# A change to a kernel

A Trainium2 kernel in Tile for eight cores. Each change is traced through the code before it is run; then its result is given, and at the end why.

## The inputs

From the reference program:

~~~python
kernel_name = 'mk_adj_preln_d2_adj_r2_1636cf'
~~~

The reference program's inputs, by name, type and shape, before any split over the cores:

~~~text
x: bfloat16 [4096, 128]
adj: bfloat16 [4096, 4096]
L0_gnn_embed: bfloat16 [128, 128]
L0_gnn_layer: bfloat16 [256, 128]
L0_gnn_embed_bias: bfloat16 [128]
L0_gnn_layer_bias: bfloat16 [128]
L1_gnn_weight: bfloat16 [128, 128]
L1_gnn_bias: bfloat16 [128]
~~~

## The kernel

This version passes the check below.

~~~python
import contextlib
import ml_dtypes
import numpy as np
import concourse.bass as bass
from concourse import mybir
F32 = mybir.dt.float32
BF16 = mybir.dt.bfloat16
U16 = mybir.dt.uint16
I32 = mybir.dt.int32
U32 = mybir.dt.uint32
AF = mybir.ActivationFunctionType
OP = mybir.AluOpType
AX = mybir.AxisListType
GROUPS = [list(range(8))]
LN_EPS = 1e-5
EPS = 1e-7
MAX_TANH = float(np.float32(1.0 - 1e-6))
MAX_TANH2 = float(np.float32(np.float64(np.float32(1.0 - 1e-6)) ** 2))
STEP = 640.0
BIG = 262144.0
SIGN = 32768.0
TINY = 1e-30
NEG_MIN = float(np.finfo(np.float32).min)
def input_shard_spec():
    c8 = ("core_a", "core_b", "hbm")
    return {"x": (c8, None), "adj": (c8, None)}
def bq(ap, n=128):
    return ap.unsqueeze(2).to_broadcast([128, 4, n])
def bf2(ap):
    return ap.unsqueeze(1).to_broadcast([128, 2, 4])
def bf(ap):
    return ap.unsqueeze(1).to_broadcast([128, 4, ap.shape[-1]])
def kernel(tc, ins, outs):
    nc = tc.nc
    V, S, G, T = nc.vector, nc.scalar, nc.gpsimd, nc.tensor
    x, adj = ins["x"], ins["adj"]
    out = outs[0]
    bf16 = ml_dtypes.bfloat16
    ident_np = np.eye(128, dtype=np.float32)
    tri_np = np.triu(np.full((128, 128), STEP, np.float32), 1) + BIG * ident_np
    const_d = nc.inline_tensor(np.concatenate([ident_np, tri_np], axis=1).astype(bf16), name="const_mats")
    p = np.arange(128)
    digit_np = np.where(p[:, None] // 16 == np.arange(8)[None, :], (p % 16 + 1)[:, None], 0)
    before_np = (p[:, None] < p[None, :]).astype(np.float32)
    limit_np = np.tile(np.repeat([32, 64, 96, 224, 384], 4), (128, 1))
    packed = np.stack([np.where(p < 96, 1, 3), np.where(p < 96, 2, 3), 4 + p // 32], axis=1)
    slot_np = (packed[:, :, None] == np.arange(8)).astype(np.float32).reshape(128, 24)
    const2_np = np.concatenate([digit_np, before_np, np.ones((128, 128)), limit_np, slot_np], axis=1)
    rows = [np.arange(1, 385), np.arange(129, 225), np.arange(1, 33), np.arange(1, 97), np.arange(33, 65)] + [np.arange(1, 33)] * 4
    count_np = np.concatenate(rows)
    count_d = nc.inline_tensor(np.tile(count_np, (128, 1)).astype(np.uint16), name="const_count")
    const2_d = nc.inline_tensor(const2_np.astype(np.float32).astype(bf16), name="const_rank")
    tab = nc.dram_tensor("pool_table", [4097, 128], BF16)
    with contextlib.ExitStack() as st:
        pool = st.enter_context(tc.sbuf_pool(name="sb", bufs=1))
        rot = st.enter_context(tc.sbuf_pool(name="rot", bufs=3))
        mkp = st.enter_context(tc.sbuf_pool(name="mkp", bufs=8))
        ps = st.enter_context(tc.psum_pool(name="ps", bufs=1))
        def sb(name, shape, dt=F32):
            return pool.tile(shape, dt, name=name)
        xs = sb("xs", [128, 4, 128], BF16)
        nc.sync.dma_start(out=xs[:], in_=x[:, :].rearrange("(p q) f -> p q f", q=4))
        cm = sb("cm", [128, 256], BF16)
        nc.scalar.dma_start(out=cm[:], in_=const_d[:, :])
        ident, tri = cm[:, 0:128], cm[:, 128:256]
        we = sb("we", [128, 128], BF16)
        nc.scalar.dma_start(out=we[:], in_=ins["L0_gnn_embed"][:, :])
        b1 = sb("b1", [128, 128], BF16)
        G.dma_start(out=b1[:], in_=ins["L0_gnn_embed_bias"][:].partition_broadcast(128))
        an = [pool.tile([128, 4, 512], BF16, tag=f"an{c}", name=f"an{c}") for c in range(8)]
        adjr = adj[:, :].rearrange("(p q) j -> p q j", q=4)
        for c in range(8):
            nc.sync.dma_start(out=an[c][:], in_=adjr[:, :, c * 512 : (c + 1) * 512])
        wl = sb("wl", [128, 2, 128], BF16)
        b2 = sb("b2", [128, 128], BF16)
        b3 = sb("b3", [128, 1], BF16)
        wg = sb("wg", [128, 128], BF16)
        cm2 = sb("cm2", [128, 308], BF16)
        digit, before, ones2 = cm2[:, 0:8], cm2[:, 8:136], cm2[:, 136:264]
        limit, slot = cm2[:, 264:284], cm2[:, 284:308]
        count = sb("count", [128, 768], U16)
        ones16 = sb("ones16", [128, 16], BF16)
        V.memset(ones16[:], 1.0)
        ones = ones16[:, 0:1]
        ex = sb("ex", [128, 4])
        V.memset(ex[:], -0.5)
        nbig = sb("nbig", [128, 1])
        V.memset(nbig[:], -(BIG - SIGN))
        nsign = sb("nsign", [128, 1])
        V.memset(nsign[:], -SIGN)
        epsc = sb("epsc", [128, 1])
        V.memset(epsc[:], LN_EPS)
        zrow = sb("zrow", [1, 128], BF16)
        V.memset(zrow[:], 0.0)
        accw = sb("accw", [128, 1024], BF16)
        accd = sb("accd", [128, 512], BF16)
        V.memset(accw[:], 0.0)
        V.memset(accd[:], 0.0)
        at = sb("at", [128, 32, 512], BF16)
        w16 = sb("w16", [128, 32, 512], U16)
        uid = [0]
        def sc(shape=(128, 4)):
            uid[0] += 1
            return pool.tile(list(shape), F32, name=f"sc{uid[0]}")
        def tt(in0, in1, op, shape=(128, 4)):
            o = sc(shape)
            V.tensor_tensor(out=o[:], in0=in0, in1=in1, op=op)
            return o
        def ts(in0, s1, op0, s2=None, op1=None):
            o = sc()
            if op1 is None:
                V.tensor_scalar(out=o[:], in0=in0, scalar1=s1, scalar2=None, op0=op0)
            else:
                V.tensor_scalar(out=o[:], in0=in0, scalar1=s1, scalar2=s2, op0=op0, op1=op1)
            return o
        def stt(in0, s, in1, op0, op1):
            o = sc()
            V.scalar_tensor_tensor(out=o[:], in0=in0, scalar=s, in1=in1, op0=op0, op1=op1)
            return o
        def rowstats(src, mv, q):
            st6 = sc((128, 6))
            V.bn_stats(out=st6[:], in_=src)
            V.bn_aggr(out=mv[:, q], in_=st6[:])
        def rowstats4(srcs, mv):
            st6 = sc((128, 4, 6))
            for q in range(4):
                V.bn_stats(out=st6[:, q], in_=srcs[q])
            for q in range(4):
                V.bn_aggr(out=mv[:, q], in_=st6[:, q])
        def gather(tags, name, srcs):
            dsts = [pool.tile([128, 8, 256], BF16, tag=tags[k], name=f"{name}_{k}") for k in range(2)]
            with tc.collective(replica_groups=GROUPS, shared_outs=[d[:] for d in dsts], sems=2) as cc:
                incs = [
                    cc.remote_dma_broadcast_einops(dsts[k][:], srcs[k][:].rearrange("p q f -> p (q f)"), remote_sem=cc.sems[k], repeat="R p f -> S p R f")
                    for k in range(2)
                ]
                for k in range(2):
                    cc.wait_inc(cc.sems[k], incs[k], acquire=[dsts[k][:]])
            return dsts
        half_tiles = [4 * r + q for half in range(2) for r in range(8) for q in (2 * half, 2 * half + 1)]
        def block(gs, t):
            r, q = divmod(t, 4)
            return gs[q // 2][:, r, (q % 2) * 128 : (q % 2 + 1) * 128]
        def bias_col(w, b, name):
            junk = pool.tile([128, 128], F32, tag="jk", name=name + "_j")
            col = sb(name + "_c", [128, 1])
            V.scalar_tensor_tensor(out=junk[:], in0=w, scalar=1.0, in1=b[:], op0=OP.mult, op1=OP.mult, accum_out=col[:])
            colb = sb(name + "_cb", [128, 1], BF16)
            V.tensor_copy(out=colb[:], in_=col[:])
            return colb
        def sumsq(b, name):
            junk = pool.tile([128, 128], F32, tag="jk", name=name + "_j")
            col = sb(name, [128, 1])
            V.scalar_tensor_tensor(out=junk[:], in0=b[:], scalar=1.0, in1=b[:], op0=OP.mult, op1=OP.mult, accum_out=col[:])
            colp = sb(name + "p", [128, 1])
            V.tensor_scalar(out=colp[:], in0=col[:], scalar1=1.0, scalar2=None, op0=OP.add)
            return col, colp
        def root(src, power):
            lg = sc()
            S.activation(lg[:], src, AF.Ln)
            res = []
            for pw in power:
                o = sc()
                S.activation(o[:], lg[:], AF.Exp, scale=pw)
                res.append(o)
            return res
        def decay(v):
            e = sc()
            S.activation(e[:], v, AF.Exp, scale=-2.0)
            return e
        def bias_cols(y2, y2p, name):
            a1 = sb(name, [128, 1])
            V.tensor_scalar(out=a1[:], in0=y2[:], scalar1=-2.0, scalar2=2.0, op0=OP.mult, op1=OP.add)
            return y2, y2p, a1
        def mob_pre(rgg, gb, cols):
            rg2 = stt(gb, 2.0, rgg[:], OP.mult, OP.mult)
            a0 = ts(rg2[:], cols[1][:], OP.add)
            a2 = ts(rg2[:], -1.0, OP.mult, cols[1][:], OP.add)
            return rg2, a0, a2
        def mob(E, rgg, pre, cols, norm=False):
            rg2, a0, a2 = pre
            y2, y2p, a1 = cols
            t = tt(a2[:], E[:], OP.mult)
            u = ts(E[:], -1.0, OP.mult, 1.0, OP.add)
            e1 = ts(E[:], 1.0, OP.add)
            dp = stt(t[:], a1[:], E[:], OP.add, OP.mult)
            ug2 = tt(u[:], rg2[:], OP.mult)
            ec = stt(e1[:], EPS, e1[:], OP.mult, OP.mult)
            D = tt(dp[:], a0[:], OP.add)
            if norm:
                z = stt(e1[:], y2[:], ug2[:], OP.mult, OP.add)
                uu = tt(u[:], u[:], OP.mult)
            else:
                zz = stt(e1[:], y2p[:], ug2[:], OP.mult, OP.add)
                ur = tt(u[:], rgg[:], OP.mult)
            dc = tt(D[:], ec[:], OP.max)
            if norm:
                qe = tt(z[:], e1[:], OP.mult)
            else:
                urz = tt(ur[:], zz[:], OP.mult)
            rd = sc()
            V.reciprocal(rd[:], dc[:])
            w2 = None
            if norm:
                qq = tt(qe[:], uu[:], OP.add)
                be = stt(E[:], 4.0, rd[:], OP.mult, OP.mult)
                r2 = tt(rd[:], rd[:], OP.mult)
                qd = tt(qq[:], D[:], OP.mult)
                zz = stt(e1[:], y2p[:], ug2[:], OP.mult, OP.add)
                w2 = tt(qd[:], r2[:], OP.mult)
                ur = tt(u[:], rgg[:], OP.mult)
                low = ts(w2[:], EPS * EPS, OP.max)
                clw = ts(w2[:], EPS * EPS, OP.max, MAX_TANH2, OP.min)
                urz = tt(ur[:], zz[:], OP.mult)
                w2 = (low, clw)
            else:
                be = stt(E[:], 4.0, rd[:], OP.mult, OP.mult)
            al = tt(urz[:], rd[:], OP.mult)
            return al, be, w2
        tr_count = [0]
        def at_tr(n, _=None):
            r, u = divmod(n, 2)
            tag = "tp" if tr_count[0] % 5 in (0, 3) else "xr"
            tr_count[0] += 1
            tpa = ps.tile([128, 1024], BF16, tag=tag, bufs=2 if tag == "tp" else 3, name="tpa")
            for v in range(2):
                for q in range(4):
                    src = an[r][:, q].rearrange("p (k s) -> p s k", s=4)[:, 2 * u + v]
                    T.transpose(tpa[:, v * 512 + q * 128 : v * 512 + (q + 1) * 128], src, ident)
            return tpa
        def at_ev(n, tpa, eng):
            dst = at[:, 2 * n : 2 * n + 2].rearrange("p t i -> p (t i)")
            if eng == "a":
                S.copy(dst, tpa[:])
            else:
                V.tensor_copy(out=dst, in_=tpa[:])
        smc = ps.tile([128, 256], F32, tag="sm", bufs=1, name="smc")
        cnt = smc[:, 16:144].rearrange("p (q t) -> p q t", q=4)
        mks = {}
        def mask(r):
            mk = mkp.tile([128, 4, 512], BF16, name="mk")
            V.tensor_scalar(
                out=mk[:].rearrange("p t i -> p (t i)"),
                in0=at[:, 4 * r : 4 * r + 4].rearrange("p t i -> p (t i)"),
                scalar1=0.0, scalar2=None, op0=OP.not_equal,
            )
            mks[r] = mk
        xrs = {}
        def rank_mm(t, tag="xr"):
            mk = mks[t // 4]
            xr = ps.tile([128, 512], F32, tag=tag, bufs=3 if tag == "xr" else 1, name="xr")
            T.matmul(xr[:], lhsT=tri, rhs=mk[:, t % 4], start=True, stop=True)
            for q in range(4):
                n = min(16, 32 - t)
                T.matmul(cnt[:, q, t : t + n], lhsT=mk[:, t % 4, q * 128 : (q + 1) * 128], rhs=ones16[:, 0:n], start=True, stop=True)
            xrs[t] = xr
        def rank_ev(t, eng):
            xr = xrs.pop(t)
            if eng == "a":
                S.activation(w16[:, t], xr[:], AF.Relu, bias=nbig[:])
            else:
                V.tensor_scalar(out=w16[:, t], in0=xr[:], scalar1=BIG - SIGN, scalar2=0.0, op0=OP.subtract, op1=OP.max)
        m1 = {}
        def first_mask(r, eng=None, lo=0, hi=4):
            if r not in m1:
                m1[r] = pool.tile([128, 4, 512], BF16, tag=f"an{r}", name=f"m1_{r}")
            src, dst = w16[:, 4 * r : 4 * r + 4], m1[r][:]
            if eng is S:
                for v in range(lo, hi, 2):
                    sq = pool.tile([128, 1024], BF16, tag="t1", name="sq")
                    S.activation(sq[:].rearrange("p (t i) -> p t i", t=2), src[:, v : v + 2], AF.Square, bias=nsign[:])
                    S.activation(dst[:, v : v + 2], sq[:].rearrange("p (t i) -> p t i", t=2), AF.Relu, bias=1.0, scale=-1.0)
            elif eng is None:
                V.tensor_scalar(
                    out=dst[:, lo:hi].rearrange("p t i -> p (t i)"), in0=src[:, lo:hi].rearrange("p t i -> p (t i)"),
                    scalar1=SIGN, scalar2=None, op0=OP.is_equal,
                )
            else:
                for v in range(lo, hi):
                    eng.tensor_scalar(out=dst[:, v], in0=src[:, v], scalar1=SIGN, scalar2=None, op0=OP.is_equal)
        cds_ps = []
        def codes(t):
            if not cds_ps:
                for k in range(2):
                    cds_ps.append(ps.tile([128, 2, 256], F32, tag="tp", bufs=2, name=f"cd{k}"))
            r, qj = divmod(t, 4)
            for q in range(4):
                n = min(32, 8 * (8 - r))
                dst = cds_ps[q // 2][:, q % 2].rearrange("p (o s) -> p o s", s=4)[:, 8 * r : 8 * r + n, qj]
                T.matmul(dst, lhsT=w16[:, t, q * 128 : (q + 1) * 128].bitcast(BF16), rhs=cm2[:, 0:n], start=True, stop=True)
        queue = list(range(32))
        order = []
        def fill_mm(k=1, tag="xr"):
            for _ in range(k):
                if queue:
                    t = queue.pop(0)
                    rank_mm(t, tag)
                    order.append(t)
        pending_codes = []
        def fill_ev(eng):
            if order:
                t = order.pop(0)
                rank_ev(t, eng)
                pending_codes.append(t)
        def fill_codes(keep=2):
            while len(pending_codes) > keep:
                codes(pending_codes.pop(0))
        PE, ACT, DVE = mybir.EngineType.PE, mybir.EngineType.Activation, mybir.EngineType.DVE
        with tc.manual_schedule(engines={PE, ACT, DVE, mybir.EngineType.Pool}):
            S.preload_act_table_set("natural_log_exp_and_others")
            h = sb("h", [128, 4, 128], BF16)
            sqj = sb("sqj", [128, 4, 128])
            mv, s2u, gg, rs, rs2 = sc((128, 4, 2)), sc(), sc(), sc(), sc()
            rowstats4([xs[:, q] for q in range(4)], mv)
            for q in range(4):
                V.tensor_scalar(out=h[:, q], in0=xs[:, q], scalar1=mv[:, q, 0:1], scalar2=0.0, op0=OP.subtract, op1=OP.max)
                S.activation(sqj[:, q], h[:, q], AF.Square, accum_out=s2u[:, q : q + 1])
            vpe = ts(mv[:, :, 1], LN_EPS, OP.add)
            G.tensor_tensor(out=rs[:], in0=vpe[:], in1=ex[:], op=OP.pow)
            tp = ps.tile([128, 512], BF16, tag="acc", bufs=1, name="tp")
            for q in range(4):
                T.transpose(tp[:, q * 128 : (q + 1) * 128], h[:, q], ident)
            hT = pool.tile([128, 512], BF16, tag="hT", name="hT")
            V.tensor_copy(out=hT[:], in_=tp[:])
            V.reciprocal(rs2[:], vpe[:])
            junk = ps.tile([128, 512], F32, tag="acc", bufs=1, name="junk")
            def keep_warm(k):
                for _ in range(k):
                    T.matmul(junk[:, 0:256], lhsT=ident, rhs=cm[:, 0:256], start=True, stop=True)
            g = ps.tile([128, 4, 128], F32, tag="w", bufs=1, name="g")
            for q in range(4):
                T.matmul(g[:, q], lhsT=hT[:, q * 128 : (q + 1) * 128], rhs=we[:], start=True, stop=True)
            ta0 = at_tr(0)
            ta1 = at_tr(1)
            s2h = tt(s2u[:], rs2[:], OP.mult)
            lo = ts(s2h[:], EPS * EPS, OP.max)
            cl = ts(s2h[:], EPS * EPS, OP.max, MAX_TANH2, OP.min)
            l1, l2 = sc(), sc()
            (rn,) = root(lo[:], (-0.5,))
            S.activation(l2[:], cl[:], AF.Ln, bias=1.0, scale=-1.0)
            n = stt(rn[:], 1.0 / MAX_TANH, cl[:], OP.max, OP.mult)
            for q in range(4):
                S.activation(sqj[:, q], g[:, q], AF.Square, accum_out=gg[:, q : q + 1])
                if q == 1:
                    S.activation(l1[:], n[:], AF.Ln, bias=1.0)
            eb = bias_col(we[:], b1, "eb")
            ycols = bias_cols(*sumsq(b1, "y1"), "y1a")
            for q in range(4):
                T.matmul(smc[:, q : q + 1], lhsT=hT[:, q * 128 : (q + 1) * 128], rhs=eb[:], start=True, stop=True)
            ta2 = at_tr(2)
            keep_warm(3)
            ggc = ts(gg[:], TINY, OP.max)
            rtg, rgg = root(ggc[:], (0.5, -0.5))
            kr = tt(rn[:], rs[:], OP.mult)
            ta = stt(l2[:], -0.5, l1[:], OP.mult, OP.add)
            tk = tt(ta[:], kr[:], OP.mult)
            ta3 = at_tr(3)
            keep_warm(3)
            nv = tt(tk[:], rtg[:], OP.mult)
            eg = decay(nv[:])
            at_ev(0, ta0, "a")
            at_ev(1, ta1, "a")
            pre = mob_pre(rgg, smc[:, 0:4], ycols)
            ta4 = at_tr(4)
            keep_warm(8)
            ta5 = at_tr(5)
            keep_warm(8)
            ta6 = at_tr(6)
            keep_warm(8)
            al, be, (low, clw) = mob(eg, rgg, pre, ycols, norm=True)
            l1w, l2w = sc(), sc()
            t1 = pool.tile([128, 4, 128], F32, tag="t1", name="t1")
            t2 = pool.tile([128, 4, 128], F32, tag="t2", name="t2")
            lgw, rnw = sc(), sc()
            for q in (0, 1):
                S.activation(t2[:, q], b1[:], AF.Copy, scale=be[:, q : q + 1])
            S.activation(lgw[:], low[:], AF.Ln)
            S.activation(l2w[:], clw[:], AF.Ln, bias=1.0, scale=-1.0)
            S.activation(rnw[:], lgw[:], AF.Exp, scale=-0.5)
            for q in (2, 3):
                S.activation(t2[:, q], b1[:], AF.Copy, scale=be[:, q : q + 1])
            for q in range(4):
                V.scalar_tensor_tensor(out=t1[:, q], in0=g[:, q], scalar=al[:, q : q + 1], in1=t2[:, q], op0=OP.mult, op1=OP.add)
                if q == 1:
                    nw = stt(rnw[:], 1.0 / MAX_TANH, clw[:], OP.max, OP.mult)
            S.activation(l1w[:], nw[:], AF.Ln, bias=1.0)
            tw = stt(l2w[:], -0.5, l1w[:], OP.mult, OP.add)
            rl = tt(rnw[:], tw[:], OP.mult)
            v0 = [pool.tile([128, 2, 128], BF16, tag=f"v0_{k}", name=f"v0_{k}") for k in range(2)]
            for q in range(4):
                if q % 2:
                    S.activation(v0[q // 2][:, q % 2], t1[:, q], AF.Copy, scale=rl[:, q : q + 1])
                else:
                    V.tensor_scalar(out=v0[q // 2][:, q % 2], in0=t1[:, q], scalar1=rl[:, q : q + 1], scalar2=None, op0=OP.mult)
            g0 = gather(("ga0", "ga1"), "g0", v0)
            G.dma_start(out=wl[:], in_=ins["L0_gnn_layer"][:, :].rearrange("(c k) f -> k c f", c=2))
            G.dma_start(out=b2[:], in_=ins["L0_gnn_layer_bias"][:].partition_broadcast(128))
            G.dma_start(out=b3[:], in_=ins["L1_gnn_bias"][:].unsqueeze(1))
            G.dma_start(out=cm2[:], in_=const2_d[:, :])
            G.dma_start(out=wg[:], in_=ins["L1_gnn_weight"][:, :])
            G.dma_start(out=count[:], in_=count_d[:, :])
            G.dma_start(out=tab[0:1, :], in_=zrow[:])
            mt = ps.tile([128, 512], F32, tag="acc", bufs=1, name="mt")
            ahead = [2, 3, 4, 5, 6]
            tas = dict(zip(ahead, (ta2, ta3, ta4, ta5, ta6)))
            waiting = [8, 10, 7, 12, 9, 14, 11, 13, 15]
            steps = ahead + waiting
            for k, n in enumerate(steps[:10]):
                at_ev(n, tas.pop(n), "a" if k % 5 in (1, 3) else "v")
                if waiting:
                    m = waiting.pop(0)
                    tas[m] = at_tr(m)
            hq1 = sb("hq1", [128, 4, 128])
            ss1 = sc()
            rest = steps[10:]
            for k, t in enumerate(half_tiles):
                T.matmul(mt[:], lhsT=block(g0, t), rhs=at[:, t], start=(k == 0), stop=(k == 31))
                if k in (1, 4, 7, 10) and rest:
                    n = rest.pop(0)
                    at_ev(n, tas.pop(n), "a" if len(rest) % 2 else "v")
                if k == 12:
                    l1b = bias_col(wl[:, 0], b2, "l1b")
                    l2b = bias_col(wl[:, 1], b2, "l2b")
                    zcols = bias_cols(*sumsq(b2, "y2"), "y2a")
                    for r in range(8):
                        mask(r)
                if k == 14:
                    for q in range(4):
                        T.matmul(smc[:, 4 + q : 5 + q], lhsT=hT[:, q * 128 : (q + 1) * 128], rhs=l1b[:], start=True, stop=True)
                    hq1p = ps.tile([128, 4, 128], F32, tag="w", bufs=1, name="hq1p")
                    for q in range(4):
                        T.matmul(hq1p[:, q], lhsT=hT[:, q * 128 : (q + 1) * 128], rhs=wl[:, 0], start=True, stop=True)
                    for q in range(4):
                        S.activation(hq1[:, q], hq1p[:, q], AF.Copy, scale=rs[:, q : q + 1])
                if k in (16, 18, 20, 22, 24, 26):
                    fill_mm()
                    fill_ev("a")
            fill_mm(2)
            gl1 = tt(smc[:, 4:8], rs[:], OP.mult)
            mT = pool.tile([128, 512], BF16, tag="mT", name="mT")
            msq = pool.tile([128, 512], BF16, tag="msq", name="msq")
            S.activation(msq[:], mt[:], AF.Square)
            S.copy(mT[:], mt[:])
            junk = ps.tile([128, 512], F32, tag="acc", bufs=1, name="junk2")
            fill_ev("a")
            for q in range(4):
                T.matmul(smc[:, 8 + q : 9 + q], lhsT=msq[:, q * 128 : (q + 1) * 128], rhs=ones, start=True, stop=True)
            mc = ts(smc[:, 8:12], TINY, OP.max)
            fill_ev("v")
            rootm, rm = root(mc[:], (0.5, -0.5))
            mq = ps.tile([128, 4, 128], F32, tag="w", bufs=1, name="mq")
            for q in range(4):
                T.matmul(mq[:, q], lhsT=mT[:, q * 128 : (q + 1) * 128], rhs=wl[:, 1], start=True, stop=True)
            for q in range(4):
                T.matmul(smc[:, 12 + q : 13 + q], lhsT=mT[:, q * 128 : (q + 1) * 128], rhs=l2b[:], start=True, stop=True)
            gbm = sc()
            V.tensor_copy(out=gbm[:], in_=smc[:, 12:16])
            fill_mm(3)
            keep_warm(4)
            em = decay(rootm[:])
            fill_ev("a")
            fill_mm(1)
            keep_warm(4)
            fill_ev("a")
            fill_mm(1)
            keep_warm(9)
            t1 = pool.tile([128, 4, 128], F32, tag="t1", name="t1b")
            t2 = pool.tile([128, 4, 128], F32, tag="t2", name="t2b")
            qv = sb("qv", [128, 4, 128])
            gg2 = sc()
            def qvec(q):
                V.scalar_tensor_tensor(out=qv[:, q], in0=mq[:, q], scalar=ram[:, q : q + 1], in1=hq1[:, q], op0=OP.mult, op1=OP.add)
            e1m = ts(em[:], 1.0, OP.add)
            um = ts(em[:], -1.0, OP.mult, 1.0, OP.add)
            rem = sc()
            V.reciprocal(rem[:], e1m[:])
            urm = tt(um[:], rm[:], OP.mult)
            thm = tt(um[:], rem[:], OP.mult)
            ram = tt(urm[:], rem[:], OP.mult)
            th2 = tt(thm[:], thm[:], OP.mult)
            qvec(0)
            nc2 = tt(th2[:], s2h[:], OP.add)
            gb2 = tt(gbm[:], ram[:], OP.mult)
            loc = ts(nc2[:], EPS * EPS, OP.max)
            clc = ts(nc2[:], EPS * EPS, OP.max, MAX_TANH2, OP.min)
            l1c, l2c, lgc, rnc = sc(), sc(), sc(), sc()
            S.activation(lgc[:], loc[:], AF.Ln)
            S.activation(l2c[:], clc[:], AF.Ln, bias=1.0, scale=-1.0)
            S.activation(rnc[:], lgc[:], AF.Exp, scale=-0.5)
            qvec(1)
            qvec(2)
            for q in (0, 1):
                S.activation(t2[:, q], qv[:, q], AF.Square, accum_out=gg2[:, q : q + 1])
            ncl = stt(rnc[:], 1.0 / MAX_TANH, clc[:], OP.max, OP.mult)
            S.activation(l1c[:], ncl[:], AF.Ln, bias=1.0)
            fill_ev("a")
            qvec(3)
            for q in (2, 3):
                V.scalar_tensor_tensor(out=t1[:, q], in0=qv[:, q], scalar=1.0, in1=qv[:, q], op0=OP.mult, op1=OP.mult, accum_out=gg2[:, q : q + 1])
            tcn = stt(l2c[:], -0.5, l1c[:], OP.mult, OP.add)
            ggq = ts(gg2[:], TINY, OP.max)
            rtq, rgq = root(ggq[:], (0.5, -0.5))
            tkc = tt(tcn[:], rnc[:], OP.mult)
            gb2 = tt(gb2[:], gl1[:], OP.add)
            nv2 = tt(tkc[:], rtq[:], OP.mult)
            eq = decay(nv2[:])
            pre2 = mob_pre(rgq, gb2[:], zcols)
            alz, bez, _ = mob(eq, rgq, pre2, zcols)
            for k in range(10):
                fill_mm()
                fill_ev("a")
                if k >= 2:
                    fill_codes(len(pending_codes) - 2)
            x1 = sb("x1", [128, 4, 128])
            h1 = [pool.tile([128, 2, 128], BF16, tag=f"v0_{k}", name=f"h1_{k}") for k in range(2)]
            mv1 = sc((128, 4, 2))
            G.tensor_scalar(out=t1[:, 3], in0=b2[:], scalar1=bez[:, 3:4], scalar2=None, op0=OP.mult)
            G.tensor_tensor(out=t1[:, 3], in0=t1[:, 3], in1=xs[:, 3], op=OP.add)
            for q in range(3):
                V.scalar_tensor_tensor(out=t1[:, q], in0=b2[:], scalar=bez[:, q : q + 1], in1=xs[:, q], op0=OP.mult, op1=OP.add)
            for q in range(4):
                V.scalar_tensor_tensor(out=x1[:, q], in0=qv[:, q], scalar=alz[:, q : q + 1], in1=t1[:, q], op0=OP.mult, op1=OP.add)
            rowstats4([x1[:, q] for q in range(4)], mv1)
            lg1, rs1 = sc(), sc()
            S.activation(lg1[:], mv1[:, :, 1], AF.Ln, bias=epsc[:])
            S.activation(rs1[:], lg1[:], AF.Exp, scale=-0.5)
            for q in (0, 2):
                V.tensor_scalar(out=t1[:, q], in0=x1[:, q], scalar1=mv1[:, q, 0:1], scalar2=0.0, op0=OP.subtract, op1=OP.max)
            nmr = stt(mv1[:, :, 0], -1.0, rs1[:], OP.mult, OP.mult)
            for q in (0, 2):
                V.tensor_scalar(out=h1[q // 2][:, q % 2], in0=t1[:, q], scalar1=rs1[:, q : q + 1], scalar2=None, op0=OP.mult)
                S.activation(h1[q // 2][:, q % 2 + 1], x1[:, q + 1], AF.Relu, bias=nmr[:, q + 1 : q + 2], scale=rs1[:, q + 1 : q + 2])
            g1 = gather(("gb0", "gb1"), "g1", h1)
            k = 0
            while queue or order:
                fill_mm()
                fill_ev("v" if k % 2 else "a")
                k += 1
                if queue:
                    fill_codes()
            ut = ps.tile([128, 512], F32, tag="acc", bufs=1, name="ut")
            for k, t in enumerate(half_tiles):
                T.matmul(ut[:], lhsT=block(g1, t), rhs=at[:, t], start=(k == 0), stop=(k == 31))
                if k in (3, 5, 7):
                    fill_codes((7 - k) // 2)
            cds = pool.tile([128, 4, 256], F32, tag="cds", name="cds")
            S.activation(cds[:, 0:2], cds_ps[0][:], AF.Copy, scale=-(2.0**122))
            S.activation(cds[:, 2:4], cds_ps[1][:], AF.Copy, scale=-(2.0**122))
            cmx = sb("cmx", [128, 4, 32])
            V.tensor_copy(out=cmx[:], in_=cnt)
            some = sb("some", [128, 4, 32])
            for r in (4, 5):
                first_mask(r, G)
            deg, nonempty = sc(), sc()
            mx1 = sc((128, 1))
            V.tensor_scalar(out=some[:], in0=cmx[:], scalar1=1.0, scalar2=None, op0=OP.min)
            V.tensor_reduce(out=deg[:], in_=cmx[:], axis=AX.X, op=OP.add)
            V.tensor_reduce(out=nonempty[:], in_=some[:], axis=AX.X, op=OP.add)
            V.tensor_reduce(out=mx1[:], in_=cmx[:], axis=AX.XY, op=OP.max)
            b3f = sb("b3f", [128, 1])
            V.tensor_copy(out=b3f[:], in_=b3[:])
            degb = ts(deg[:], 0.0, OP.is_equal, NEG_MIN, OP.mult)
            for r in range(4):
                first_mask(r)
            x1d = sb("x1d", [128, 4, 128])
            G.tensor_tensor(out=x1d[:], in0=x1[:], in1=bq(degb[:]), op=OP.add)
            mx8 = sb("mx8", [128, 32])
            ix8 = sb("ix8", [128, 32], U32)
            for q in range(4):
                V.max(out=mx8[:, q * 8 : q * 8 + 8], in_=cds[:, q])
            for q in range(4):
                V.max_index(out=ix8[:, q * 8 : q * 8 + 8], in_max=mx8[:, q * 8 : q * 8 + 8], in_values=cds[:, q])
            mi = sb("mi", [128, 32], I32)
            V.tensor_copy(out=mi[:], in_=mx8[:])
            ix3 = sb("ix3", [128, 32], U32)
            V.tensor_scalar(out=ix3[:], in0=ix8[:], scalar1=3, scalar2=None, op0=OP.bitwise_and)
            base = sb("base", [128, 32])
            V.tensor_scalar(out=base[:], in0=ix8[:], scalar1=16.0, scalar2=-3.0, op0=OP.mult, op1=OP.add)
            dg = sb("dg", [128, 5, 32], I32)
            for k in range(5):
                V.tensor_scalar(out=dg[:, k], in0=mi[:], scalar1=5 * k, scalar2=31, op0=OP.logical_shift_right, op1=OP.bitwise_and)
            V.scalar_tensor_tensor(out=base[:], in0=ix3[:], scalar=-15.0, in1=base[:], op0=OP.mult, op1=OP.add)
            cand = sb("cand", [128, 5, 32])
            V.scalar_tensor_tensor(out=cand[:], in0=dg[:], scalar=4.0, in1=base[:].unsqueeze(1).to_broadcast([128, 5, 32]), op0=OP.mult, op1=OP.add)
            V.scalar_tensor_tensor(out=cand[:], in0=dg[:], scalar=0.0, in1=cand[:], op0=OP.is_gt, op1=OP.mult)
            J = sb("J", [128, 4, 8])
            for q in range(4):
                V.max(out=J[:, q], in_=cand[:, :, q * 8 : q * 8 + 8])
            has = sb("has", [128, 4, 8])
            V.tensor_scalar(out=has[:], in0=J[:], scalar1=0.0, scalar2=None, op0=OP.is_gt)
            ind = sb("ind", [128, 5, 4], BF16)
            V.tensor_copy(out=ind[:, 0], in_=has[:, :, 4])
            for k in range(4):
                V.tensor_tensor(out=ind[:, k + 1], in0=has[:, :, 3 - k], in1=has[:, :, 4 - k], op=OP.subtract)
            jh = sb("jh", [128, 4, 2, 8], BF16)
            V.tensor_copy(out=jh[:, :, 0], in_=J[:])
            V.tensor_tensor(out=jh[:, :, 1], in0=J[:], in1=jh[:, :, 0], op=OP.subtract)
            pos = smc[:, 144:164]
            indf = ind[:].rearrange("p c q -> p (c q)")
            T.matmul(pos, lhsT=before, rhs=indf, start=True, stop=False)
            for k in range(19):
                T.matmul(smc[:, 145 + k : 164], lhsT=ones2, rhs=indf[:, k : k + 1].to_broadcast([128, 19 - k]), start=False, stop=(k == 18))
            later = tt(deg[:], nonempty[:], OP.subtract)
            found = sc()
            V.tensor_reduce(out=found[:], in_=has[:], axis=AX.X, op=OP.add)
            pp = sc((128, 20))
            V.scalar_tensor_tensor(out=pp[:], in0=pos, scalar=1.0, in1=indf, op0=OP.add, op1=OP.mult)
            pe = sc()
            V.tensor_reduce(out=pe[:], in_=pp[:].rearrange("p (c q) -> p q c", c=5), axis=AX.X, op=OP.add)
            X = sb("X", [128, 4, 768], BF16)
            for q in range(4):
                V.tensor_scalar(out=X[:, q], in0=count[:], scalar1=pe[:, q : q + 1], scalar2=None, op0=OP.is_equal)
            fl = sb("fl", [128, 29])
            V.tensor_tensor(out=fl[:, 9:29], in0=pp[:], in1=limit, op=OP.is_gt)
            V.tensor_tensor(out=fl[:, 0:4], in0=found[:], in1=later[:], op=OP.not_equal)
            V.tensor_scalar(out=fl[:, 4:8], in0=mx8[:].rearrange("p (q k) -> p q k", q=4)[:, :, 0], scalar1=float(2**24), scalar2=None, op0=OP.is_ge)
            V.tensor_scalar(out=fl[:, 8:9], in0=mx1[:], scalar1=6.0, scalar2=None, op0=OP.is_gt)
            f1b = sb("f1b", [128, 1], BF16)
            V.tensor_reduce(out=f1b[:], in_=fl[:], axis=AX.X, op=OP.max)
            first_mask(6)
            uT = pool.tile([128, 512], BF16, tag="mT", name="uT")
            pT = pool.tile([128, 512], BF16, tag="msq", name="pT")
            pr = [sb(f"pr{k}", [128, 256], BF16) for k in range(2)]
            prw = pool.tile([128, 512], BF16, tag="hT", name="prw")
            zps, pts = [], []
            for hf in range(2):
                hs = slice(hf * 256, (hf + 1) * 256)
                S.copy(uT[:, hs], ut[:, hs])
                zp = ps.tile([128, 256], F32, tag="w" if hf == 0 else "xr", bufs=1 if hf == 0 else 3, name="zp")
                T.matmul(zp[:], lhsT=wg[:], rhs=uT[:, hs], start=True, stop=True)
                zps.append(zp)
            for hf in range(2):
                hs = slice(hf * 256, (hf + 1) * 256)
                S.activation(pT[:, hs], zps[hf][:], AF.Relu, bias=b3f[:])
                pt = ps.tile([128, 256], BF16, tag="xr", bufs=3, name="pt")
                for q in range(2):
                    T.transpose(pt[:, q * 128 : (q + 1) * 128], pT[:, hf * 256 + q * 128 : hf * 256 + (q + 1) * 128], ident)
                pts.append(pt)
            for hf in range(2):
                S.copy(pr[hf][:], pts[hf][:])
            for hf in range(2):
                S.copy(prw[:, hf * 256 : (hf + 1) * 256], pr[hf][:])
            table = tab[1:4097, :].rearrange("(R p q) f -> p R (q f)", R=8, q=4)
            g2 = [pool.tile([128, 8, 256], BF16, tag=f"ga{k}", name=f"g2_{k}") for k in range(2)]
            with tc.collective(replica_groups=GROUPS, shared_outs=[g2[0][:], table, g2[1][:]], sems=3) as cc:
                incs = []
                for dst, src, sem in ((g2[0][:], pr[0][:], 0), (table, prw[:], 1), (g2[1][:], pr[1][:], 2)):
                    incs.append(cc.remote_dma_broadcast_einops(dst, src, remote_sem=cc.sems[sem], repeat="R p f -> S p R f"))
                for dst, sem in ((g2[0][:], 0), (table, 1), (g2[1][:], 2)):
                    cc.wait_inc(cc.sems[sem], incs[sem], acquire=[dst])
            XT = sb("XT", [128, 3, 512], BF16)
            xtp = [ps.tile([128, 512], BF16, tag="xr", bufs=3, name="xtp") for _ in range(3)]
            for q in range(4):
                for e in range(3):
                    T.transpose(xtp[e][:, q * 128 : (q + 1) * 128], X[:, q, e * 128 : (e + 1) * 128], ident)
            for e in range(3):
                S.copy(XT[:, e], xtp[e][:])
            pk = ps.tile([128, 6, 16], F32, tag="w", bufs=1, name="pk")
            for e in range(6):
                for q in range(4):
                    T.matmul(pk[:, e], lhsT=X[:, q, e * 128 : (e + 1) * 128], rhs=jh[:, q].rearrange("p a k -> p (a k)"), start=(q == 0), stop=(q == 3))
            T.matmul(smc[:, 244:245], lhsT=ones2, rhs=f1b[:], start=True, stop=True)
            first_mask(7)
            jcs = sc((128, 6, 16))
            V.tensor_copy(out=jcs[:], in_=pk[:])
            okb = sc((128, 1))
            V.tensor_scalar(out=okb[:], in0=smc[:, 244:245], scalar1=0.0, scalar2=None, op0=OP.is_equal)
            V.tensor_tensor(out=jcs[:, :, 0:8], in0=jcs[:, :, 0:8], in1=jcs[:, :, 8:16], op=OP.add)
            idxc = sb("idxc", [128, 3, 2], I32)
            idxp = sb("idxp", [128, 3], I32)
            jsel = sc((128, 3, 8))
            jsum = sc((128, 3))
            V.scalar_tensor_tensor(out=jsel[:], in0=jcs[:, 3:6, 0:8], scalar=okb[:], in1=slot.rearrange("p (a k) -> p a k", a=3), op0=OP.mult, op1=OP.mult)
            V.tensor_reduce(out=jsum[:], in_=jsel[:], axis=AX.X, op=OP.add)
            V.tensor_copy(out=idxp[:], in_=jsum[:])
            V.tensor_scalar(out=idxc[:], in0=jcs[:, 0:3, 0:2], scalar1=okb[:], scalar2=None, op0=OP.mult)
            nok = sc((128, 1))
            V.tensor_scalar(out=nok[:], in0=okb[:], scalar1=-1.0, scalar2=1.0, op0=OP.mult, op1=OP.add)
            mx1b = sb("mx1b", [128, 1], BF16)
            V.tensor_tensor(out=mx1b[:], in0=mx1[:], in1=nok[:], op=OP.mult)
            def fetch(name, idx):
                dst = sb(name, [128, 128], BF16)
                G.indirect_dma_start(out=dst[:], out_offset=None, in_=tab[:, :], in_offset=bass.IndirectOffsetOnAxis(ap=idx, axis=0))
                return dst
            f7 = fetch("f7", idxp[:, 2:3])
            f5 = fetch("f5", idxp[:, 0:1])
            f6 = fetch("f6", idxp[:, 1:2])
            f0 = fetch("f0", idxc[:, 0, 0:1])
            f4 = fetch("f4", idxc[:, 0, 1:2])
            f1 = fetch("f1", idxc[:, 1, 0:1])
            f2 = fetch("f2", idxc[:, 2, 0:1])
            def first_mm(t, tag, bufs):
                w = ps.tile([128, 512], F32, tag=tag, bufs=bufs, name="pw")
                r, q = divmod(t, 4)
                T.matmul(w[:], lhsT=g2[q // 2][:, r, (q % 2) * 128 : (q % 2 + 1) * 128], rhs=m1[r][:, q], start=True, stop=True)
                return w
            def direct(w):
                V.tensor_tensor(out=accd[:], in0=w[:], in1=accd[:], op=OP.max)
            todo = list(half_tiles)
            gpm = sb("gpm", [128, 64], BF16)
            gpm4 = sb("gpm4", [128, 32], BF16)
            units = "PDPDPDPPDPPDPPDPPPP"
            done = []
            def finish():
                kind, src = done.pop(0)
                acc = accw if kind == "P" else accd
                V.tensor_tensor(out=acc[:], in0=src[:], in1=acc[:], op=OP.max)
            for k, unit in enumerate(units):
                if unit == "P":
                    cp = rot.tile([128, 1024], BF16, tag="cp", name="cp")
                    for v in range(2):
                        w = first_mm(todo.pop(0), "xr", 3)
                        S.copy(cp[:, v * 512 : (v + 1) * 512], w[:])
                    done.append(("P", cp))
                else:
                    done.append(("D", first_mm(todo.pop(0), "tp", 2)))
                if k >= 2:
                    finish()
                if k == 14:
                    gpt = ps.tile([128, 3, 128], BF16, tag="acc", bufs=1, name="gpt")
                    for e, src in enumerate((f7, f5, f6)):
                        T.transpose(gpt[:, e], src[:], ident)
                    V.tensor_reduce(out=gpm4[:], in_=gpt[:, 0].rearrange("f (s e) -> f e s", s=4), axis=AX.X, op=OP.max)
                    V.tensor_copy(out=gpm[:].rearrange("f (a e) -> f a e", a=2), in_=gpt[:, 1:3, 96:128])
                    V.tensor_tensor(out=gpm[:, 0:32], in0=gpm[:, 0:32], in1=gpm4[:], op=OP.max)
                if k == 6:
                    mxt = ps.tile([1, 128], BF16, tag="acc", bufs=1, name="mxt")
                    T.transpose(mxt[:], mx1b[:], ident)
                    mxi = sb("mxi", [1, 1], I32)
                    V.tensor_reduce(out=mxi[:], in_=mxt[:], axis=AX.X, op=OP.max)
                if k == 16:
                    gpb = ps.tile([64, 128], BF16, tag="acc", bufs=1, name="gpb")
                    T.transpose(gpb[:], gpm[:], ident)
                    V.tensor_tensor(out=f0[0:96], in0=f0[0:96], in1=f6[0:96], op=OP.max)
                    V.tensor_tensor(out=f1[0:96], in0=f1[0:96], in1=f5[0:96], op=OP.max)
                    V.tensor_tensor(out=f0[0:64], in0=gpb[:], in1=f0[0:64], op=OP.max)
                if k == 17:
                    V.tensor_tensor(out=f0[:], in0=f0[:], in1=f4[:], op=OP.max)
            et = ps.tile([128, 512], F32, tag="w", bufs=1, name="et")
            for e, src in enumerate((f1, f2, f0)):
                T.matmul(et[:], lhsT=src[:], rhs=XT[:, (1, 2, 0)[e]], start=(e == 0), stop=(e == 2))
            finish()
            direct(et)
            finish()
            V.tensor_tensor(out=accd[:], in0=accw[:, 0:512], in1=accd[:], op=OP.max)
            V.tensor_tensor(out=accd[:], in0=accw[:, 512:1024], in1=accd[:], op=OP.max)
        thr = sb("thr", [128, 1])
        V.memset(thr[:], SIGN + STEP)
        nmax = nc.values_load(mxi[0:1, 0:1], min_val=0, max_val=128)
        with tc.If(nmax > 1):
            with tc.For_i(1, nmax, 1):
                for t in range(32):
                    mr = rot.tile([128, 512], BF16, tag="cp", name="mr")
                    V.tensor_scalar(out=mr[:], in0=w16[:, t], scalar1=thr[:], scalar2=None, op0=OP.is_equal)
                    w = ps.tile([128, 512], F32, tag="xr", bufs=3, name="pw2")
                    T.matmul(w[:], lhsT=block(g2, t), rhs=mr[:], start=True, stop=True)
                    V.tensor_tensor(out=accd[:], in0=w[:], in1=accd[:], op=OP.max)
                V.tensor_scalar(out=thr[:], in0=thr[:], scalar1=STEP, scalar2=None, op0=OP.add)
        outr = out[:, :].rearrange("(r p q) f -> p r q f", r=8, q=4)
        ogs = []
        os_ = []
        for hf in range(2):
            fp = ps.tile([128, 2, 128], BF16, tag="tp", bufs=2, name="fp")
            for q in range(2):
                T.transpose(fp[:, q], accd[:, (2 * hf + q) * 128 : (2 * hf + q + 1) * 128], ident)
            o = sb(f"o{hf}", [128, 2, 128], BF16)
            V.tensor_tensor(out=o[:], in0=fp[:], in1=x1d[:, 2 * hf : 2 * hf + 2], op=OP.add)
            os_.append(o)
            ogs.append(pool.tile([128, 8, 256], BF16, tag=("gb0", "gb1")[hf], name=f"og{hf}"))
        with tc.collective(replica_groups=GROUPS, shared_outs=[ogs[0][:], ogs[1][:]], sems=2) as cc:
            incs = [
                cc.remote_dma_broadcast_einops(ogs[k][:], os_[k][:].rearrange("p q f -> p (q f)"), remote_sem=cc.sems[k], repeat="R p f -> S p R f")
                for k in range(2)
            ]
            for k in range(2):
                cc.wait_inc(cc.sems[k], incs[k], acquire=[ogs[k][:]])
        for hf in range(2):
            nc.sync.dma_start(out=outr[:, :, 2 * hf : 2 * hf + 2], in_=ogs[hf][:].rearrange("p r (q f) -> p r q f", q=2))
~~~

## The check

Each version is built for the chip and then run in the instruction-level simulator with its race detector on. The run must end, and the outputs must be finite and agree with the reference within bounds. A version can fail by a data race, a semaphore race, a deadlock, NaN or inf, wrong values, a read of memory that it has not written, or a refusal by the build. The simulator fills memory that was never written with NaN and refuses most reads of bytes that still belong to an earlier tile. Tile gives a tile its slot at its first write; tiles of one tag take their slots in the order in which the code first writes them, while other ready work may be reordered; a deadlock over slots is found when the kernel is built. The race detector takes semaphore waits and drains, with what follows from them, as order. Queue order serves between TensorE's matmuls and transposes, except in the row-tile case below; on another engine it does not order a compute instruction's write after an earlier compute instruction's read, whatever the distance. It also counts as data races, when nothing orders them, two engines on one PSUM bank and 32-partition quadrant, reads included; two matmuls from different row tiles of one tiling mode into one bank and quadrant; and two Pool instructions in which different Q7 cores both read or both write the same 16 partitions, the cores being counted from each operand's start partition. A wait on an engine's compute instruction covers its earlier compute instructions. Most reads of SBUF or PSUM bytes last written under another tensor's name are refused, padding included.

## Change 1, to the kernel above

~~~diff
--- before.py
+++ after.py
@@ -94,8 +94,6 @@
         V.memset(zrow[:], 0.0)
         accw = sb("accw", [128, 1024], BF16)
         accd = sb("accd", [128, 512], BF16)
-        V.memset(accw[:], 0.0)
-        V.memset(accd[:], 0.0)
         at = sb("at", [128, 32, 512], BF16)
         w16 = sb("w16", [128, 32, 512], U16)
         uid = [0]
@@ -694,17 +692,30 @@
                 r, q = divmod(t, 4)
                 T.matmul(w[:], lhsT=g2[q // 2][:, r, (q % 2) * 128 : (q % 2 + 1) * 128], rhs=m1[r][:, q], start=True, stop=True)
                 return w
-            def direct(w):
-                V.tensor_tensor(out=accd[:], in0=w[:], in1=accd[:], op=OP.max)
             todo = list(half_tiles)
             gpm = sb("gpm", [128, 64], BF16)
             gpm4 = sb("gpm4", [128, 32], BF16)
-            units = "PDPDPDPPDPPDPPDPPPP"
-            done = []
+            units = "PQPPQPPPQPPPQPPP"
+            done, first = [], []
+            def vmax(o, a, b):
+                V.tensor_tensor(out=o[:], in0=a[:], in1=b[:], op=OP.max)
             def finish():
                 kind, src = done.pop(0)
-                acc = accw if kind == "P" else accd
-                V.tensor_tensor(out=acc[:], in0=src[:], in1=acc[:], op=OP.max)
+                if kind == "Q":
+                    if "Q" not in first:
+                        vmax(accd, src[0], src[1])
+                    else:
+                        two = rot.tile([128, 512], BF16, tag="two", bufs=2, name="two")
+                        vmax(two, src[0], src[1])
+                        vmax(accd, two, accd)
+                    first.append("Q")
+                elif "P" in first:
+                    vmax(accw, src, accw)
+                elif first and first[-1] != "Q":
+                    vmax(accw, first[-1], src)
+                    first.append("P")
+                else:
+                    first.append(src)
             for k, unit in enumerate(units):
                 if unit == "P":
                     cp = rot.tile([128, 1024], BF16, tag="cp", name="cp")
@@ -713,37 +724,36 @@
                         S.copy(cp[:, v * 512 : (v + 1) * 512], w[:])
                     done.append(("P", cp))
                 else:
-                    done.append(("D", first_mm(todo.pop(0), "tp", 2)))
-                if k >= 2:
+                    done.append(("Q", [first_mm(todo.pop(0), "tp", 2) for _ in range(2)]))
+                if k >= 1:
                     finish()
-                if k == 14:
+                if k == 11:
                     gpt = ps.tile([128, 3, 128], BF16, tag="acc", bufs=1, name="gpt")
                     for e, src in enumerate((f7, f5, f6)):
                         T.transpose(gpt[:, e], src[:], ident)
                     V.tensor_reduce(out=gpm4[:], in_=gpt[:, 0].rearrange("f (s e) -> f e s", s=4), axis=AX.X, op=OP.max)
                     V.tensor_copy(out=gpm[:].rearrange("f (a e) -> f a e", a=2), in_=gpt[:, 1:3, 96:128])
                     V.tensor_tensor(out=gpm[:, 0:32], in0=gpm[:, 0:32], in1=gpm4[:], op=OP.max)
-                if k == 6:
+                if k == 5:
                     mxt = ps.tile([1, 128], BF16, tag="acc", bufs=1, name="mxt")
                     T.transpose(mxt[:], mx1b[:], ident)
                     mxi = sb("mxi", [1, 1], I32)
                     V.tensor_reduce(out=mxi[:], in_=mxt[:], axis=AX.X, op=OP.max)
-                if k == 16:
+                if k == 13:
                     gpb = ps.tile([64, 128], BF16, tag="acc", bufs=1, name="gpb")
                     T.transpose(gpb[:], gpm[:], ident)
                     V.tensor_tensor(out=f0[0:96], in0=f0[0:96], in1=f6[0:96], op=OP.max)
                     V.tensor_tensor(out=f1[0:96], in0=f1[0:96], in1=f5[0:96], op=OP.max)
                     V.tensor_tensor(out=f0[0:64], in0=gpb[:], in1=f0[0:64], op=OP.max)
-                if k == 17:
+                if k == 14:
                     V.tensor_tensor(out=f0[:], in0=f0[:], in1=f4[:], op=OP.max)
             et = ps.tile([128, 512], F32, tag="w", bufs=1, name="et")
             for e, src in enumerate((f1, f2, f0)):
                 T.matmul(et[:], lhsT=src[:], rhs=XT[:, (1, 2, 0)[e]], start=(e == 0), stop=(e == 2))
             finish()
-            direct(et)
-            finish()
+            V.tensor_tensor(out=accw[:, 0:512], in0=accw[:, 0:512], in1=accw[:, 512:1024], op=OP.max)
+            V.tensor_tensor(out=accd[:], in0=et[:], in1=accd[:], op=OP.max)
             V.tensor_tensor(out=accd[:], in0=accw[:, 0:512], in1=accd[:], op=OP.max)
-            V.tensor_tensor(out=accd[:], in0=accw[:, 512:1024], in1=accd[:], op=OP.max)
         thr = sb("thr", [128, 1])
         V.memset(thr[:], SIGN + STEP)
         nmax = nc.values_load(mxi[0:1, 0:1], min_val=0, max_val=128)
~~~

### Trace

1. The diff in order.
 - The two zeroing memsets of `accw` and `accd` are removed.
 - `direct` is removed. `units` becomes `"PQPPQPPPQPPPQPPP"`, and `first` and `vmax` are added.
 - `finish` gets branches for Q and P. A new tile `two` (tag "two", bufs 2, [128,512] BF16, pool `rot`) appears.
 - A Q unit takes two PSUM tiles of tag "tp" (bufs 2). `finish()` starts at k >= 1 instead of k >= 2.
 - The side blocks move: 14→11, 6→5, 16→13, 17→14. They use tag "acc" and `f0`, `f1`, `gpm`, `mxi`.
 - The tail has one `finish()`, then folds `accw` halves, `et` and `accd`.

2. Does the count of source tiles still come to 32? The string has 16 characters, with Q at k = 1, 4, 8, 12. Each of the 4 Q units pops 2 tiles, and each of the 12 P units pops 2. That is 8 + 24 = 32, the length of `half_tiles`. The count closes.

3. Are all units finished? `finish` runs at k = 1..15, which is 15 calls, and once after the loop. Sixteen units, sixteen calls, each popping `done[0]`. Every unit is popped once; what happens to each popped unit is step 7.

4. Slots of tag "tp", bufs 2. At k = 1 both tiles of Q1 are written by matmul. They are read by `vmax` at k = 2, before the next Q at k = 4 allocates. Q4 is finished at k = 5, Q8 at 9, Q12 at 13. The earlier "tp" users, `cds_ps`, are last read by the two `S.activation(cds...)` lines, well before. No slot cycle arises. The later `fp` tiles come after Q12 is read.

5. Slots of tag "cp", bufs 3. P2 at k = 2 is held in `first` from k = 3 until k = 4, where P3 is finished. Tiles in order are P0, P2, P3, P5. P5 takes the slot of P0, whose accessors are only the two `S.copy` writes if nothing reads it. P6 needs P2's slot, read at k = 4. No wait runs backwards, so no deadlock follows from this tag.

6. Operand legality of the Q branch: `vmax(accd, src[0], src[1])`, where `src` is a list of two `ps.tile` results, both PSUM. The Trainium skill's PSUM page says that a VectorE instruction may take at most one tensor input from PSUM, and that with two the second reads as zeros with no error reported. So on the chip `src[1]` contributes zeros. The pooled values come through `AF.Relu` in `pT`, hence nonnegative, and the maximum becomes `src[0]`: the odd tile of each Q is lost. Whether the builder turns this into a refusal is not printed; the page describes no compiler refusal for this case.

7. Run `finish` by hand.
 - k = 0: P0 is appended, no finish.
 - k = 1: `done` is P0, Q1; P0 is popped. `"P" in first` is false on an empty list; `first and ...` is falsy; the else branch gives `first = [cp0]`.
 - k = 2: Q1 is popped. `"Q" not in first` holds, since the only entry is a tile. `accd` is written; `first = [cp0, "Q"]`.
 - k = 3: P2 is popped. "P" is absent. `first[-1] != "Q"` is false because the last entry is "Q". The else branch gives `first = [cp0, "Q", cp2]`.
 - k = 4: P3 is popped. `first[-1]` is cp2, so `vmax(accw, first[-1], src)` takes cp2 and cp3; "P" is appended.
 - k = 5: Q4 takes the `two` path. k = 6: P5 goes through `vmax(accw, src, accw)`.
 - Middle, k = 9: Q8 takes `two`. Last call: P15 goes through `accw`.
 Is cp0 read anywhere afterwards? Only `first[-1]` is ever used as an operand, and `first[0]` is never indexed. cp0 holds `half_tiles[0]` and `half_tiles[1]`, tiles t = 0 and t = 1. Their products never enter `accw` or `accd`.

8. Could another path supply them? The gathers `f0..f7` take indices from `J`, whose candidates are the positions decoded from `cds`, with `found` compared against `later = deg - nonempty`; they are the neighbours beyond the first in a tile. The `For_i` loop starts at `thr` = SIGN + STEP, the second neighbour of each tile. First neighbours in t = 0 and t = 1 (the x rows they hold on core 0) come only from `m1[0][:, 0]` and `m1[0][:, 1]` in P0. Nothing replaces them.

9. Removed memsets: is each accumulator written before it is read? `accd` is first written whole by Q1 at k = 2. `accw` is first written whole, [128,1024], by the cp2/cp3 maximum at k = 4, and first read at k = 6. No unwritten read. Losing the zero floor matters little, since the masked products are nonnegative.

10. Moved blocks. `mxt` at k = 5, `gpt` at 11, `gpb` at 13 keep their order on tag "acc", each read on VectorE before the next allocation. `f0[0:64]` at k = 13 still reads `gpm` computed at k = 11. The `f4` maximum at 14 precedes `et`. The tail reads `et` with one SBUF input, which is legal. `two` adds 2 × 1024 = 2048 bytes per partition, a small growth.

11. Weighing: the dropped P0 is certain on every schedule and gives finite, too small maxima for columns whose largest neighbour is a first neighbour in tiles 0 or 1. The double PSUM input adds a second loss of the same sign on the chip's behaviour, or might be refused by a builder check that the lines do not show. No ordering or slot fault was found. The forecast is finite wrong outputs, with a build refusal as the nearest alternative.

Verdict before the run: it gives wrong values (chance of passing: 4 in 100).

### Result

The version was refused by the build.

~~~text
AssertionError: tensor_tensor: in0 and in1 cannot both be in PSUM; an instruction reads at most one non-scalar input from PSUM (copy one to SBUF first)
~~~

## Trying a fix

Step 6 found this: in `vmax(accd, src[0], src[1])` the message's `in0` and `in1` are both "tp" PSUM tiles, and `vmax(two, src[0], src[1])` repeats it. One must reach SBUF first. The patch also mends step 7's lost cp0, by reading `first[0]`.

~~~diff
--- before.py
+++ after.py
@@ -704,14 +704,16 @@
                 if kind == "Q":
                     if "Q" not in first:
-                        vmax(accd, src[0], src[1])
+                        S.copy(accd[:], src[0][:])
+                        vmax(accd, src[1], accd)
                     else:
                         two = rot.tile([128, 512], BF16, tag="two", bufs=2, name="two")
-                        vmax(two, src[0], src[1])
+                        S.copy(two[:], src[0][:])
+                        vmax(two, src[1], two)
                         vmax(accd, two, accd)
                     first.append("Q")
                 elif "P" in first:
                     vmax(accw, src, accw)
-                elif first and first[-1] != "Q":
-                    vmax(accw, first[-1], src)
+                elif first and first[0] != "Q":
+                    vmax(accw, first[0], src)
                     first.append("P")
                 else:
~~~

Each Q maximum now has one PSUM and one SBUF input, and `accd` is still written whole before it is read. At k = 3 the maximum of cp0 and cp2 starts `accw`, before P5 reuses cp0's slot, so all 32 tiles enter. The added copies depend only on earlier instructions and need no new tile. The remaining risk is the SBUF total, to which `two` adds 2048 bytes per partition, and it looks small. Chance of passing: 88 in 100.

The patched version passed the check.

The pass confirms the three replacements together; none was tested alone, so no run shows the loss of cp0, and the patched version was not run on a chip. The patch cures the fault and keeps the pairs. It gives up their direct maximum: VectorE now waits for a ScalarE copy made in `finish`. That copy could instead stand where the Q unit is issued, as a P unit's copies do.

## Why change 1 failed

The rule that decides is at most one non-scalar input from PSUM per instruction. The build enforces it, and the Trainium skill's PSUM page states the same limit for VectorE. Before the change, a D unit gave `finish` one PSUM tile as `src`, with the SBUF tile `accd` as the other input, and a P unit gave it an SBUF tile, so the rule was kept.

On a chip. The build refuses this version, so no program exists and nothing reaches a chip.

The trace in hindsight. Step 6 found the deciding line and the rule, then stopped at "the page describes no compiler refusal for this case" and left open whether the builder refuses the operands. Step 11 then put finite wrong values above the refusal, and the verdict named them; the refusal came instead. The memory of each operand is known while the kernel is built, before any value exists, and the check's own list of failures includes "a refusal by the build". Both operands are printed as `ps` tiles, so the breach of the rule could be read off the code.

Step 7 holds on recount, but no run showed its effect on values. The patched version takes the first P tile back by `first[0]`, which the "Q" appended between the two P tiles does not disturb.

To carry over. When a change gives one VectorE instruction two tensor inputs, as `in0` and `in1` here, check which memory each comes from; scalar operands do not count. For `tensor_tensor`, two non-scalar inputs from PSUM are refused by the build, so that fault comes before any wrong value found in the same code.
